# A change to a kernel

A Trainium2 kernel in raw Bass. Each change is traced through the code before it is run; then its result is given, and at the end why.

## The inputs

From the reference program:

~~~python
kernel_name = 'mk_gnn_preln_d4_gnn_r8_5c6352'
~~~

The reference program's inputs, by name, type and shape:

~~~text
x: float32 [3750, 256]
src: int32 [63750]
dst: int32 [63750]
edge_attr_64: float32 [63750, 64]
edge_type_8: int32 [63750]
L0_gnn_conv_weights: float32 [8, 4, 256, 64]
L0_gnn_attn_l: float32 [8, 4, 64]
L0_gnn_attn_r: float32 [8, 4, 64]
L0_gnn_h_bias: float32 [256]
L1_gnn_W: float32 [256, 10]
L1_gnn_bias: float32 [10]
L1_gnn_cluster_emb: float32 [10, 256]
L2_gnn_eps: float32 []
L2_gnn_ee_w1: float32 [64, 256]
L2_gnn_ee_b1: float32 [256]
L2_gnn_ee_w2: float32 [256, 256]
L2_gnn_ee_b2: float32 [256]
L2_gnn_w1: float32 [256, 1024]
L2_gnn_b1: float32 [1024]
L2_gnn_g1: float32 [1024]
L2_gnn_be1: float32 [1024]
L2_gnn_w2: float32 [1024, 1024]
L2_gnn_b2: float32 [1024]
L2_gnn_g2: float32 [1024]
L2_gnn_be2: float32 [1024]
L2_gnn_w3: float32 [1024, 256]
L2_gnn_b3: float32 [256]
L2_gnn_bn_g: float32 [256]
L2_gnn_bn_b: float32 [256]
L3_gnn_gamma: float32 [256]
L3_gnn_beta: float32 [256]
L3_gnn_W_l: float32 [256, 256]
L3_gnn_b_l: float32 [256]
L3_gnn_W_r: float32 [256, 256]
~~~

## The kernel

This version passes the check below. Parts that the changes do not touch are left out, as marked.

~~~python
from contextlib import ExitStack
import concourse.bass as bass
from concourse import mybir
P = 128
F32 = mybir.dt.float32
BF16 = mybir.dt.bfloat16
I32 = mybir.dt.int32
ALU = mybir.AluOpType
ACT = mybir.ActivationFunctionType
AX = mybir.AxisListType.X
DVE = mybir.EngineType.DVE
PE = mybir.EngineType.PE
BIG = 1e30
LN_EPS = 1e-5
class Steps:
    def __init__(self, eng, sem):
        self.eng, self.sem, self.n, self.u, self.per = eng, sem, 0, None, 0
    def __call__(self, ins):
        self.n += 1
        ins.then_inc(self.sem, 1)
        self.eng.wait_ge(self.sem, self.n if self.u is None else self.u * self.per + self.n)
    def enter(self, u, per):
        self.u, self.per, self.first = u, per, self.n
    def leave(self, trips):
        assert self.n - self.first == self.per, (self.n - self.first, self.per)
        self.n, self.u = self.first + trips * self.per, None
def gnn(nc, x, src, dst, edge_attr, edge_type, conv_w, attn_l, attn_r, h_bias, gcn_w, gcn_b, cluster,
        eps, ee_w1, ee_b1, ee_w2, ee_b2, w1, b1, g1, be1, w2, b2, g2, be2, w3, b3, bn_g, bn_b,
        gamma, beta, w_l, b_l, w_r, out):
    N, D = x.shape
    E = src.shape[0]
    R, H, _, DH = conv_w.shape
    RH = R * H
    K = gcn_w.shape[1]
    HID = w1.shape[1]
    ED = edge_attr.shape[1]
    KH = HID // P
    NT = -(-N // P)
    NJ = NT // 2
    NTAIL = N - (NT - 1) * P
    NPAD = NT * P
    LB, LT = 4, 125
    T = LB * LT
    IT = T // 10
    IL = IT // 2
    EFULL = E // P
    ETAIL = E - EFULL * P
    AW = NPAD + 40
    assert D == 2 * P and R * D == 2048 and NT % 2 == 0 and AW >= N + P and T * P >= E and EFULL == T - 2
    RW = D + H
    NB = 20
    NS = T // NB
    HB_ = H * NB
    assert NS * NB == T and R * RW * 2 + 4096 <= 8256
    PAD_DST = 8000.0
    feat_d = nc.dram_tensor("feat_d", (NPAD, R * RW), F32).ap()
    y_d = nc.dram_tensor("y_d", (NPAD, K), F32).ap()
    h2_d = nc.dram_tensor("h2_d", (NPAD, D), F32).ap()
    AD = 512 + NPAD
    TR = T - 1
    a_d = nc.dram_tensor("a_d", (NPAD, AD), BF16).ap()
    rel_d = nc.dram_tensor("rel_d", (T * P,), BF16).ap()
    with ExitStack() as ctx:
        def sb(name, shape, dt=F32):
            return ctx.enter_context(nc.sbuf_tensor(name, shape, dt))
        def sem(name):
            return ctx.enter_context(nc.semaphore(name))
        PS = ctx.enter_context(nc.psum_tensor("PS", [P, 8, 512], F32))
        X = sb("X", [P, NT, D])
        SUMS = sb("SUMS", [P, 5, AW])
        SL = sb("SL", [P, 10, D])
        OHB = sb("OHB", [P, 1280])
        AL = sb("AL", [P, 2048])
        BG = sb("BG", [P, 15872])
        DREL = sb("DREL", [P, T + 5])
        IDXST = sb("IDXST", [P, T], I32)
        IDXS = sb("IDXS", [P, T], I32)
        BASE = sb("BASE", [1, T], I32)
        VAL = sb("VAL", [P, T], BF16)
        IDENT = sb("IDENT", [P, P])
        IOTA = sb("IOTA", [P, P])
        IOTP = sb("IOTP", [P, 2])
        EPSC = sb("EPSC", [P, 1])
        W1A = sb("W1A", [ED + 1, D])
        EW2 = sb("EW2", [P, 2, D])
        GW = sb("GW", [P, 2, K])
        CE = sb("CE", [K, D])
        CW = sb("CW", [P, K])
        GB = sb("GB", [P, K])
        STAT = sb("STAT", [P, 2, 12])
        XST = sb("XST", [P, NT, 6])
        MV = sb("MV", [P, NT, 2])
        RS = sb("RS", [P, NT])
        NBI = sb("NBI", [P, NT])
        DG = sb("DG", [P, NT])
        COL = sb("COL", [P, 16])
        COL8 = sb("COL8", [P, 4, KH])
        SM = sb("SM", [P, 2, 8])
        YM = sb("YM", [P, 2, 8])
        QC = sb("QC", [LT, 4, LB])
        QI = sb("QI", [LT, 2, LB], I32)
        ONES = sb("ONES", [P, P])
        ACC, HS = SUMS[:, 0:3, :], SUMS[:, 3:5, :]
        AG = SUMS[:, 1:3, :]
        DEG = SUMS[:, 0, :]
        B2C, B1C, CSUM, CB2, SC2 = COL[:, 0:2], COL[:, 2:4], COL[:, 4:6], COL[:, 6:8], COL[:, 8:9]
        ACF = ACC.rearrange("p a n -> p (a n)")
        HSF = HS.rearrange("p a n -> p (a n)")
        SLF = SL[:, :, :].rearrange("p a n -> p (a n)")
        WALL = ACF[:, 0:4096].rearrange("p (c n) -> p c n", c=2)
        ATT = ACF[:, 4096:8192].rearrange("p (i n) -> p i n", i=2)
        STAGE = ACF[:, 4096:4096 + 2 * R * RW].rearrange("p (i r n) -> p i r n", i=2, r=R)
        D80 = ACF[0:HB_, 8256:8256 + NS * P].bitcast(I32).rearrange("p (b e) -> p b e", e=P)
        TF, STF = (HSF[0:LT, 5280 + 512 * i:5792 + 512 * i] for i in range(2))
        RELQ = HSF[0:LT, 6304:6560].bitcast(BF16)
        KFR, KBR, JNR = (HSF[0:1, 5280 + 264 * i:5544 + 264 * i].bitcast(BF16)[:, 0:NS * (NB + 1)]
                         .rearrange("o (b k) -> o b k", b=NS) for i in range(3))
        DI, SI, TI = (SLF[0:LT, 512 * i:512 * i + 512].bitcast(I32) for i in range(3))
        DF, SF = (SLF[0:LT, 1536 + 512 * i:2048 + 512 * i] for i in range(2))
        RELF = SLF[0:LT, 0:512]
        TM = HSF[:, 0:T * R].rearrange("p (t r) -> p t r", r=R)
        OHT = HSF[:, 4000:5280].bitcast(BF16).rearrange("p (h q e) -> p h q e", h=2, q=2)
        ELS = HSF[:, 6560:6560 + NT * RH].rearrange("p (t r) -> p t r", r=RH)
        CONT = SLF[0:HB_, 0:1614].bitcast(BF16)[:, 0:NS * (P + 1)].rearrange("p (b e) -> p b e", b=NS)
        HB = SLF[:, 1664:1664 + D]
        EXT = SLF[:, 1920:1920 + 2 * NB * (H + 1)].rearrange("p (i k c) -> p i k c", i=2, k=NB)
        SEL = SLF[0:HB_, 2120:2504].rearrange("p (c n) -> p c n", c=3)
        ET = HSF[:, 0:HB_]
        FS, MX, GX = (HSF[0:HB_, 128 + P * i:256 + P * i] for i in range(3))
        ARG, EXS = HSF[0:HB_, 512:513 + P], HSF[0:HB_, 704:705 + P]
        SFR, SBR, KF4, KB4 = (HSF[0:1, 896 + 128 * i:896 + 128 * i + H * (NB + 1)] for i in range(4))
        CFB = HSF[0:1, 1408:1408 + 2 * HB_].rearrange("o (i n) -> o i n", i=2)
        RDN = HSF[:, 1600:1600 + NT * H].rearrange("p (t h) -> p t h", h=H)
        KEY, MULT = HSF[:, 1760:1760 + T], HSF[:, 2260:2260 + T]
        ZRO = HSF[:, 2816:2816 + AD // 4].bitcast(BF16)
        TCOL = HSF[:, 4000:4000 + T]
        IDXA = HSF[:, 4500:4500 + T].bitcast(I32)
        SAME = HSF[:, 5000:5128].bitcast(BF16).rearrange("p (i n) -> p i n", i=2)
        BROW = OHB[0:1, 320:320 + T]
        RING = BG[:, 0:3 * NB * RW].rearrange("p (i k n) -> p i k n", i=3, k=NB)
        HT = BG[:, 0:2 * NPAD].rearrange("p (c n) -> p c n", c=2)
        SA = BG[:, 2 * NPAD:15872]
        RB = SA[:, 6144:6784].bitcast(BF16).rearrange("p (h e) -> p h e", h=2)
        QR = SA[0:1, 6784:6784 + T].bitcast(I32)
        TMP = OHB[:, 0:10 * RH].rearrange("p (h n) -> p h n", h=2)
        ER = SA[:, 2048:2048 + NT * RH]
        ERB = SA[:, 3200:3200 + (NT + 1) * 3 * RH // 2].bitcast(BF16)
        AW_ = SA[:, 3072:3200].rearrange("p (c n) -> p c n", c=2)
        JR, WR, KR, LR = (BG[0:1, 512 * i:512 * i + T + 1] for i in range(4))
        HTR = BG[:, 15360:15872].rearrange("p (i c n) -> p i c n", i=2, c=2)
        CSR = AL[:, D:2 * D].rearrange("p (c n) -> p c n", c=2)
        OH = OHB[:, :].rearrange("p (k n) -> p k n", k=10)
        EA = AL[:, 0:320].rearrange("p (k n) -> p k n", k=5)
        EAT = AL[0:ED + 1, 320:960].rearrange("p (k n) -> p k n", k=5)
        Y = AL[:, 960:960 + NT * K].rearrange("p (t k) -> p t k", k=K)
        HM = [BG[:, 15104:15616], AL[:, 1260:1772], BG[:, 15616:15872]]
        Z = AL[:, 1260:1260 + NT * K].rearrange("p (t k) -> p t k", k=K)
        ZM = AL[:, 1560:1560 + NT]
# ... lines 159 to 161 left out
        BR = [BG[:, 13312:14336], BG[:, 12288:13312]]
        SLOTS = [SL, BG[:, 10240:12800].rearrange("p (k n) -> p k n", k=10)]
        STRS = [SLF[0:K, 0:20 * P], BG[0:K, 10240:10240 + 10 * P]]
        B3R, GNR, BNR = (BG[:, 14336 + D * i:14336 + D * (i + 1)] for i in range(3))
        ZR = AL[:, :].rearrange("p (i n) -> p i n", i=2)
        H1T = SLF[:, 0:2048].rearrange("p (i c n) -> p i c n", i=2, c=KH)
        HIN = OHB[:, 0:512].rearrange("p (i c n) -> p i c n", i=2, c=2)
        H2R = OHB[:, 512:1024].rearrange("p (i n) -> p i n", i=2)
        WRAW = HSF[:, 0:1024].rearrange("p (w o n) -> p w o n", w=2, o=2)
        WLR = HSF[:, 1024:2048].rearrange("p (w c n) -> p w c n", w=2, c=2)
        HALL = BG[:, 0:NT * D].rearrange("p (t n) -> p t n", n=D)
        VB = OHB[:, 0:1024].rearrange("p (c n) -> p c n", c=2)
        AR = [(SLF[:, 512 * k:512 * k + 512] if k < 5 else AL[:, 512 * k - 2560:512 * k - 2048]).bitcast(BF16)
              for k in range(7)]
        AF = [BG[:, 7680 + 1024 * k:8704 + 1024 * k] for k in range(7)]
        GROUPS = [(1024 * g, min(1024, AD - 1024 * g)) for g in range(-(-AD // 1024))]
        GMR, BTR, BLR = (HSF[:, 2048 + D * i:2048 + D * (i + 1)] for i in range(3))
        S = {}
        def s(name):
            if name not in S:
                S[name] = sem(name)
            return S[name]
        AGG_BANKS = [0, 1, 3, 7]
        gath = [sem(f"gathered{k}") for k in range(4)]
        rows_in = [sem(f"rows_in{k}") for k in range(3)]
        PE_MARKS = {n: i + 1 for i, n in enumerate((
            "cw_ps", "base_ps", "f0_den", "n1_ps", "cb2_ps", "f1_tp", "w3_ps"))}
        DVE_MARKS = {n: i + 1 for i, n in enumerate((
# ... lines 190 to 193 left out
        before = [16 * IT] * 2 + [16 * NJ] * 4 + [2 * 16 * 2 * IT]
        PS_E = PS[0:HB_, 2, 0:P]
        PS_IOTA = PS[:, 2, P:2 * P]
        PS_FIRST, PS_LAST = (PS[0:1, 4, i * H * (NB + 1):(i + 1) * H * (NB + 1)] for i in range(2))
        PS_CARRY = PS[0:HB_, 5, 0:2]
        PS_EX = PS[:, 6, 0:HB_]
        PS_RESC = PS[:, 6, 128:131]
        def gathered(eng, g, w, b, h):
            eng.wait_ge(gath[2 * b + h], 5 * 16 * (IL * (g - 2) + w + 1))
        def sum_bank(g, t):
            return AGG_BANKS[t % 4]
        def oh_count(g, u, h):
            return (2 * IT + 1) * (g - 1) + 2 * u + h + 1
        def mine(eng, ins, name, value):
            ins.then_inc(s(name), 1)
            eng.wait_ge(s(name), value)
# ... lines 210 to 222 left out
        def ring_size(l):
            return 20 if l == 2 else 10
        def ring(l, t):
            k = t % ring_size(l)
            return SLOTS[k // 10][:, k % 10, :]
        def bc(ap, shape):
            return ap.broadcast_to(shape)
        def rows(d, t):
            return d[bass.ds(t * P, P), :]
        block = ctx.enter_context(nc.Block())
        @block.sync
        def _(sp):
            def load(dst_ap, src_ap, name):
                sp.dma_start(dst_ap, src_ap).then_inc(s(name), 16)
            def row(ap, n):
                return ap.partition_broadcast(n)
            sp.wait_ge(s("edge_pads"), 4)
            for a, t in ((dst, DI), (src, SI), (edge_type, TI)):
                v = t.rearrange("t (b e) -> t b e", b=LB)
# ... lines 242 to 245 left out
            for h in range(H):
                nb = (NS - 1) * NB
                k = EFULL - nb
                load(D80[h * NB:(h + 1) * NB, 0:NS - 1, :], dst[0:nb * P].rearrange("(b t e) -> t b e", b=NS - 1, e=P), "dst_in")
                load(D80[h * NB:h * NB + k, NS - 1, :], dst[nb * P:EFULL * P].rearrange("(t e) -> t e", e=P), "dst_in")
                load(D80[h * NB + k:h * NB + k + 1, NS - 1, 0:ETAIL], dst[EFULL * P:E].rearrange("(o e) -> o e", o=1),
                     "dst_in")
            load(X[:, 0:NT - 1, :], x[0:(NT - 1) * P, :].rearrange("(t p) d -> p t d", p=P), "x_in")
            sp.wait_ge(s("x_tail_zero"), 1)
            load(X[0:NTAIL, NT - 1, :], x[(NT - 1) * P:N, :], "x_in")
            for c in range(2):
                load(WALL[:, c, :].rearrange("p (r d) -> p r d", r=RH),
                     conv_w.rearrange("r h i d -> i (r h) d")[c * P:(c + 1) * P], "conv_in")
            load(ATT[:, 0, :], row(attn_l.rearrange("r h d -> (r h d)"), P), "conv_in")
            load(ATT[:, 1, :], row(attn_r.rearrange("r h d -> (r h d)"), P), "conv_in")
            with nc.allow_non_contiguous_dma(reason="small weight columns"):
                load(W1A[0:ED, :], ee_w1, "small_in")
                load(W1A[ED:ED + 1, :], ee_b1.rearrange("(o n) -> o n", o=1), "small_in")
                load(EW2[:, :, :], ee_w2.rearrange("(c p) n -> p c n", p=P), "small_in")
                load(GW[:, :, :], gcn_w.rearrange("(c p) n -> p c n", p=P), "small_in")
                load(CE[:, :], cluster, "small_in")
                load(GB[:, :], row(gcn_b, P), "small_in")
                load(B2C, ee_b2.rearrange("(c p) -> p c", p=P), "small_in")
                load(B1C, ee_b1.rearrange("(c p) -> p c", p=P), "small_in")
                load(SC2, eps.partition_broadcast(P), "small_in")
                for c in range(2):
                    load(ZR[:, 0, c * K:(c + 1) * K], cluster.rearrange("k (c p) -> c p k", p=P)[c], "small_in")
                for i, a in enumerate((g1, be1, g2, be2)):
                    load(COL8[:, i, :], a.rearrange("(c p) -> p c", p=P), "small_in")
            sp.wait_ge(s("dve_mark"), DVE_MARKS["relq_ready"])
            load(rel_d.rearrange("(b t e) -> t b e", b=LB, e=P), RELQ.rearrange("t (b e) -> t b e", b=LB), "rel_out")
            sp.wait_ge(s("n0_tp"), NT)
            load(HB, row(h_bias, P), "hb_in")
            sp.wait_ge(s("rel_out"), 16)
            with sp.Fori(0, IT) as u:
                for h in range(2):
                    sp.wait_ge(s("oht_ready"), 2 * u + h + 1)
                    load(RB[:, h, :], rel_d[bass.ds((10 * u + 5 * h) * P, 5 * P)].partition_broadcast(P), f"rb_in{h}")
            sp.wait_ge(s("zero_ready"), 1)
            for t in range(NT):
                sp.wait_ge(s("agg_ps"), 20 + 15 * t)
                load(rows(a_d, t).rearrange("p (a n) -> p a n", a=2), bc(ZRO.unsqueeze(1), [P, 2, AD // 2]), "a_zero")
            sp.wait_ge(s("dve_mark"), DVE_MARKS["y_ready"])
            load(y_d.rearrange("(t p) k -> p t k", p=P), Y, "y_out")
            load(W1S, w1.rearrange("(c p) n -> p c n", p=P), "mlp_in")
            load(W2S, w2.rearrange("(c p) n -> p c n", p=P), "mlp_in")
            for t, a in ((BR[0], b1), (B3R, b3), (GNR, bn_g), (BNR, bn_b)):
                load(t, row(a, P), "mlp_in")
            ea_even = edge_attr[0:EFULL * P, :].rearrange("(v q p) f -> p v q f", q=2, p=P)
            def edge_rows(par, u, last):
                sp.wait_ge(s("ea_used"), IT * par + u + 1)
                load(EA[:, 0:4, :], ea_even[:, bass.ds(5 * u, 4), par, :], "ea_in")
                if not last:
                    load(EA[:, 4:5, :], ea_even[:, bass.ds(5 * u + 4, 1), par, :], "ea_in")
                elif par == 0:
                    load(EA[0:ETAIL, 4, :], edge_attr[EFULL * P:E, :], "ea_in")
                else:
                    load(EA[:, 4, :], ea_even[:, 5 * u + 3, par, :], "ea_in")
            sp.wait_ge(s("f0_done"), NT)
            with sp.Fori(0, IT - 1) as u:
                edge_rows(0, u, False)
            edge_rows(0, IT - 1, True)
            for q in range(NT // 5):
                sp.wait_ge(s("n2_hr"), 5 * q + 5)
                k = 5 * q % 10
                load(h2_d[5 * q * P:5 * (q + 1) * P, :].rearrange("(t p) d -> p t d", p=P),
                     SLOTS[q // 2 % 2][:, k:k + 5, :], f"h2_out{min(q, 2)}")
            with sp.Fori(0, IT - 1) as u:
                edge_rows(1, u, False)
            edge_rows(1, IT - 1, True)
            sp.wait_ge(s("agg_ps"), 3 * T + 20)
            load(BR[1], row(b2, P), "mlp_late")
            load(W3S, w3.rearrange("(c p) n -> p c n", p=P), "mlp_late")
            for j in pairs(sp):
                for i in range(2):
                    sp.wait_ge(s(f"h2r_free{i}"), j + 1)
                    load(H2R[:, i, :], rows(h2_d, 2 * j + i), f"h2r_in{i}")
            for i in range(2):
                sp.wait_ge(s(f"m_y{i}"), NJ)
            for w, a in ((0, w_l), (1, w_r)):
                load(WRAW[:, w, :, :], a.rearrange("(o p) n -> p o n", p=P), "l3_in")
            for t, a in ((GMR, gamma), (BTR, beta), (BLR, b_l)):
                load(t, row(a, P), "l3_in")
            for i in range(2):
                sp.wait_ge(s(f"h2r_free{i}"), NJ + 1)
            sp.wait_ge(s("a_set"), 16 * TR)
            for g, (c0, w) in enumerate(GROUPS):
                for t in range(NT):
                    n = NT * g + t
                    if n >= len(AR):
                        sp.wait_ge(s("a_cast"), n - len(AR) + 1)
                    sp.dma_start(AR[n % len(AR)][:, 0:w], a_d[t * P:(t + 1) * P, c0:c0 + w])                        .then_inc(landed[n % len(AR)], 16)
            for q in range(NT // 5):
                sp.wait_ge(s("o_ready"), 5 * q + 5)
                n = 5 if q < NT // 5 - 1 else 4
                load(out[5 * q * P:(5 * q + n) * P, :].rearrange("(t p) d -> p t d", p=P), X[:, 5 * q:5 * q + n, :], "out")
            load(out[(NT - 1) * P:N, :], X[0:NTAIL, NT - 1, :], "out")
            sp.wait_ge(s("out"), 16 * (NT // 5 + 1))
            for i in range(2):
                sp.wait_ge(s(f"stage_out{i}"), 16 * NJ)
            sp.wait_ge(s("y_out"), 16)
        @block.gpsimd
        def _(pool):
            step = Steps(pool, s("pool_steps"))
            step(pool.memset(IDENT[:, :], 0.0))
            pool.affine_select(out=IDENT[:, :], in_=IDENT[:, :], compare_op=ALU.not_equal, fill=1.0, base=0,
                               pattern=[[-1, P]], channel_multiplier=1).then_inc(s("const_ready"), 1)
            pool.iota(IOTA[:, :], pattern=[[1, P]], base=0, channel_multiplier=0,
                      allow_small_or_imprecise_dtypes=True).then_inc(s("const_ready"), 1)
            pool.iota(IOTP[:, :], pattern=[[P, 2]], base=0, channel_multiplier=1,
                      allow_small_or_imprecise_dtypes=True).then_inc(s("const_ready"), 1)
            def gather(g, table, width):
                for t in range(T):
                    if t % 5 == 0:
                        pool.wait_ge(s("agg_ps"), T * (g - 1) + t + 5)
                    pool.indirect_dma_start(
                        SLOTS[t // 10 % 2][:, t % 10, 0:width], None, table,
                        bass.IndirectOffsetOnAxis(ap=IDXS[:, t:t + 1], axis=0),
                    ).then_inc(gath[t // 5 % 4], 16)
            def gather_feat(table):
                for t in range(T):
                    if t % 5 == 0 and t >= 3 * NB:
                        pool.wait_ge(s("agg_ps"), t - 3 * NB + 5 + 20)
                    pool.indirect_dma_start(
                        RING[:, t // NB % 3, t % NB, :], None, table,
                        bass.IndirectOffsetOnAxis(ap=IDXST[:, t:t + 1], axis=0),
                    ).then_inc(rows_in[t // NB % 3], 16)
            pool.wait_ge(s("n0_tp"), NT)
            step(pool.memset(SEL, 0.0))
            step(pool.affine_select(out=SEL[:, 0, :], in_=SEL[:, 0, :], compare_op=ALU.not_equal, fill=1.0, base=NB,
                                    pattern=[[-NB, P]], channel_multiplier=1))
            for c in range(2):
                v = SEL[:, 1 + c, :].rearrange("p (h n) -> p h n", h=2)
                step(pool.affine_select(out=v, in_=v, compare_op=ALU.not_equal, fill=1.0, base=-2 * NB * c,
                                        pattern=[[-NB, 2], [0, DH]], channel_multiplier=1))
            pool.memset(EXT, 1.0).then_inc(s("sel_ready"), 1)
            pool.wait_ge(s("dve_mark"), DVE_MARKS["er_all"])
            step(pool.iota(TCOL, pattern=[[1, T]], base=0, channel_multiplier=0, allow_small_or_imprecise_dtypes=True))
            pool.memset(ZRO, 0.0).then_inc(s("zero_ready"), 1)
            pool.wait_ge(s("idx_ready"), 2)
            for i in range(2):
                pool.wait_ge(s(f"stage_out{i}"), 16 * NJ)
            gather_feat(feat_d.rearrange("n (r d) -> (n r) d", r=R))
            pool.wait_ge(s("y_out"), 16)
            gather(2, y_d, K)
            pool.wait_ge(s("h2_out0"), 16)
            pool.wait_ge(s("h2_out1"), 16)
            pool.wait_ge(s("h2_out2"), 16 * (NT // 5 - 2))
            pool.wait_ge(s("n2_tp"), NT)
            gather(3, h2_d, D)
            pool.wait_ge(s("a_zero"), 16 * NT)
            pool.wait_ge(s("dve_mark"), DVE_MARKS["adj_ready"])
            for t in range(TR):
                pool.indirect_dma_start(
                    a_d.rearrange("n (w o) -> (n w) o", o=1), bass.IndirectOffsetOnAxis(ap=IDXST[:, t:t + 1], axis=0),
                    VAL[:, t:t + 1], None,
                ).then_inc(s("a_set"), 16)
            for i in range(2):
                pool.wait_ge(s(f"m_y{i}"), NJ)
                pool.wait_ge(s(f"m_hin{i}"), NJ)
            pool.memset(AG, 0.0).then_inc(s("acc_zero"), 1)
        @block.scalar
        def _(act):
            step = Steps(act, s("act_steps"))
            def rstd(l):
                act.wait_ge(s("norm_stats"), l + 1)
                act.activation(RS[:, :], MV[:, :, 1], ACT.Sqrt, bias=EPSC[:, 0:1]).then_inc(s("norm_sqrt"), 1)
                act.wait_ge(s("norm_scale"), l + 1)
            def norm_ring(l):
                rstd(l)
                n = ring_size(l)
                for t in range(NT):
                    if t >= n:
                        act.wait_ge(s(("n0_tp", "n1_used", "n2_tp")[l]), t - n + 1)
                    if l == 2 and t >= n and t % 5 == 0:
                        act.wait_ge(s(f"h2_out{(t - n) // 5}"), 16)
                    act.activation(ring(l, t), X[:, t, :], ACT.Relu, scale=RS[:, t:t + 1],
                                   bias=NBI[:, t:t + 1]).then_inc(s(f"n{l}_hr"), 1)
            norm_ring(0)
            act.wait_ge(s("small_in"), 16 * 15)
            act.activation(B1C, B1C, ACT.Relu).then_inc(s("b1_relu"), 1)
            act.wait_ge(s("elr_done"), 2 * 4)
            for t in range(NT):
                i = t % 2
                if t >= 2:
                    act.wait_ge(s(f"stage_out{i}"), 16 * (t // 2))
                act.activation(STAGE[:, i, :, D:RW], ELS[:, t, :].rearrange("p (r h) -> p r h", r=R),
                               ACT.Copy).then_inc(s("tab_el"), 1)
                for q in range(4):
                    act.wait_ge(s("tab_ps"), 4 * t + q + 1)
                    act.activation(STAGE[:, i, 2 * q:2 * q + 2, 0:D], PS[:, 4 + q, :].rearrange("p (r n) -> p r n", r=2),
                                   ACT.Copy).then_inc(s("tab_free"), 1)
                act.wait_ge(s("tab_free"), 4 * t + 8)
                act.wait_ge(s("tab_el"), t + 1)
                act.dma_start(rows(feat_d, t), STAGE[:, i, :, :].rearrange("p r n -> p (r n)")).then_inc(s(f"stage_out{i}"), 16)
            for i in range(2):
                act.wait_ge(s(f"stage_out{i}"), 16 * NJ)
            act.wait_ge(s("cont_ready"), 1)
            act.activation(ACF, bc(EPSC[:, 0:1], [P, 3 * AW]), ACT.Copy, scale=0.0).then_inc(s("acc_zero"), 1)
            def soft_exp(b):
                act.wait_ge(s("e_shift"), b + 1)
                act.activation(EXS, ARG, ACT.Exp).then_inc(s("e_exp"), 1)
            def soft_take(b):
                act.wait_ge(s("ex_ps"), b + 1)
                act.activation(EXT[:, b % 2, :, 1:H + 1].rearrange("p k h -> p h k"),
                               PS_EX.rearrange("p (h k) -> p h k", h=H), ACT.Copy).then_inc(s("ex_sb"), 1)
            act.wait_ge(s("sel_ready"), 1)
            soft_exp(0)
            soft_take(0)
            for b in range(NS):
                act.wait_ge(s("ex_sb"), b + 1)
                for k in range(NB):
                    if b + 1 < NS and k == 13:
                        soft_exp(b + 1)
                    for q in range(H):
                        v = RING[:, b % 3, k, q * DH:(q + 1) * DH]
                        last = act.activation(v, v, ACT.Copy, scale=EXT[:, b % 2, k, 1 + q:2 + q])
                    last.then_inc(s("msg_ready"), 1)
                    if b + 1 < NS and k == 18:
                        soft_take(b + 1)
            for c in range(8):
                act.wait_ge(s("deg_ps"), c + 1)
                n = min(512, AW - 512 * c)
                act.activation(DEG[:, 512 * c:512 * c + n], PS[:, 4 + c % 4, 0:n], ACT.Copy).then_inc(s("deg_sb"), 1)
            act.wait_ge(s("dve_mark"), DVE_MARKS["dg_in"])
            act.activation(DG[:, :], DG[:, :], ACT.Sqrt, bias=1.0).then_inc(s("dg_sqrt"), 1)
            norm_ring(1)
            def edge_hidden(par):
                with act.Fori(0, IT) as u:
                    n = IT * par + u
                    act.wait_ge(s("ea_used"), n + 2)
                    act.activation(EAT[0:ED, 0:4, :], PS[0:ED, 2, :].rearrange("p (k n) -> p k n", k=4), ACT.Copy)
                    act.activation(EAT[0:ED, 4, :], PS[0:ED, 6, D:D + P], ACT.Copy).then_inc(s("ea_t"), 1)
                    for q in range(3):
                        act.wait_ge(s("hid_ps"), 3 * n + q + 1)
                        act.activation(HM[q], PS[:, 4 + q, 0:512 if q < 2 else D], ACT.Relu).then_inc(s("hid_ready"), 1)
            edge_hidden(0)
            act.wait_ge(s("dve_mark"), DVE_MARKS["z_shift"])
            act.activation(Z, Z, ACT.Exp).then_inc(s("z_exp"), 1)
            act.wait_ge(s("dve_mark"), DVE_MARKS["z_soft"])
            for q in range(-(-NT // 4)):
                n = min(4, NT - 4 * q)
# ... lines 488 to 492 left out
            def hidden_norm(i, j, l):
                n = 2 * j + l + 1
                act.wait_ge(s(f"m_var{i}"), n)
                act.activation(SM[:, i, 2:3], SM[:, i, 1:2], ACT.Sqrt, bias=EPSC[:, 0:1]).then_inc(s(f"m_sqrt{i}"), 1)
                act.wait_ge(s(f"m_scale{i}"), n)
                act.activation(ZR[:, i, :], ZR[:, i, :], ACT.Identity, scale=SM[:, i, 3:4],
                               bias=SM[:, i, 4:5]).then_inc(s(f"m_z{i}"), 1)
            def hidden_relu(i, j, l):
                act.wait_ge(s(f"m_t{i}"), 2 * j + l + 1)
                for c in range(KH):
                    last = act.activation(H1T[:, i, c, :], PS[:, 4 + 2 * i + c // 4, (c % 4) * P:(c % 4 + 1) * P],
                                          ACT.Relu, scale=COL8[:, 2 * l, c:c + 1], bias=COL8[:, 2 * l + 1, c:c + 1])
                last.then_inc(s(f"m_h{i}"), 1)
# ... lines 506 to 532 left out
            def adjacent_cast(g, t):
                n, w = NT * g + t, GROUPS[g][1]
                k = n % len(AR)
                act.wait_ge(landed[k], before[k] + 16 * (n // len(AR) + 1))
                if n >= len(AF):
                    act.wait_ge(s("a_used"), n - len(AF) + 1)
                act.activation(AF[n % len(AF)][:, 0:w], AR[k][:, 0:w], ACT.Copy).then_inc(s("a_cast"), 1)
            def self_columns(t):
                act.wait_ge(s("n3_tp"), t + 1)
                if t >= 2:
                    act.wait_ge(s("n3_ps"), t - 1)
                act.activation(HTR[:, t % 2, :, :].rearrange("p c n -> p (c n)"), PS[:, 4 + t % 2, 0:D],
                               ACT.Copy).then_inc(s("n3_ht"), 1)
            for t in range(2):
                adjacent_cast(0, t)
            for t in range(NT):
                self_columns(t)
                if t + 2 < NT:
                    adjacent_cast(0, t + 2)
            for g in range(1, len(GROUPS)):
                for t in range(NT):
                    adjacent_cast(g, t)
        @block.tensor
        def _(pe):
            def turn(out_ap, in_ap, k):
                return pe.transpose(out_ap, in_ap, IDENT[0:k, 0:k])
            pe.sem_inc(s("agg_ps"), 20)
            pe.wait_ge(s("const_ready"), 3)
            pe.wait_ge(s("dve_mark"), DVE_MARKS["prep_ready"])
# ... lines 562 to 572 left out
            def turn_ring(l, t):
                pe.wait_ge(s(f"n{l}_hr"), t + 1)
                if t >= 4:
                    pe.wait_ge(s(f"n{l}_ht"), t - 3)
                turn(PS[:, t % 4, 0:P], ring(l, t)[:, 0:P], P)
                turn(PS[:, t % 4, P:D], ring(l, t)[:, P:D], P).then_inc(s(f"n{l}_tp"), 1)
# ... lines 579 to 594 left out
            def table_part(t, q):
                pe.wait_ge(s("tab_free"), 4 * t + q + 1)
                for c in range(2):
                    last = pe.matmul(PS[:, 4 + q, :], HT[:, c, t * P:(t + 1) * P], WALL[:, c, q * 512:(q + 1) * 512],
                                     start=(c == 0), stop=(c == 1))
                last.then_inc(s("tab_ps"), 1)
            def er_half(u, h, qs):
                pe.wait_ge(s("oht_ready"), 2 * u + h + 3)
                pe.wait_ge(s("er_done"), 2 * u + h + 1)
                for k in range(5):
                    o = PS[:, h, k * 3 * RH:(k + 1) * 3 * RH]
                    q = qs[5 * h + k]
                    pe.matmul(o, OHT[:, h, 0, k * P:(k + 1) * P], ERB[:, bass.ds(q, 3 * RH)], start=True, stop=False)
                    last = pe.matmul(o, OHT[:, h, 1, k * P:(k + 1) * P], ERB[:, bass.ds(q + 3 * RH, 3 * RH)],
                                     start=False, stop=True)
                last.then_inc(s("er_ps"), 1)
# ... lines 611 to 625 left out
            def soft_turn(b):
                pe.wait_ge(s("e_in"), b + 1)
                turn(PS_E, ET, P).then_inc(s("e_ps"), 1)
            def soft_ends(b):
                pe.wait_ge(s("m_local"), b + 1)
                ident = IDENT[0:HB_, 0:HB_].rearrange("p (h k) -> p h k", h=H)
                pe.matmul(PS_FIRST.rearrange("o (h k) -> o h k", h=H)[:, :, 0:NB], MX[:, 0:1], ident, is_transpose=True,
                          start=True, stop=True)
                pe.matmul(PS_LAST.rearrange("o (h k) -> o h k", h=H)[:, :, 1:NB + 1], MX[:, P - 1:P], ident,
                          is_transpose=True, start=True, stop=True).then_inc(s("ends_ps"), 1)
            def soft_carry(b):
                pe.wait_ge(s("carry"), b + 1)
                for i in range(2):
                    last = turn(PS_CARRY[:, i:i + 1], CFB[:, i, :], 1)
                last.then_inc(s("carry_ps"), 1)
            def soft_back(b):
                pe.wait_ge(s("e_exp"), b + 1)
                turn(PS_EX, EXS[:, 0:P], HB_)
                pe.matmul(PS_RESC[:, 0:1], SEL[:, 0, :], EXS[:, P:P + 1], start=True, stop=False)
                pe.matmul(PS_RESC[:, 0:1], IDENT[0:1, :], ONES[0:1, 0:1], start=False, stop=True)
                for c in range(1, 3):
                    last = pe.matmul(PS_RESC[:, c:c + 1], SEL[:, c, :], EXS[:, P:P + 1], start=True, stop=True)
                last.then_inc(s("ex_ps"), 1)
            def gat_sum(b, k):
# ... lines 650 to 658 left out
                for c in range(2):
                    last = pe.matmul(PS[:, bank, (c + 1) * P:(c + 2) * P], RING[:, b % 3, k, c * P:(c + 1) * P],
                                     OH[:, k % 10, :], start=True, stop=True)
                turn(PS[:, bank, 3 * P:4 * P], bc(KEY[:, n:n + 1], [P, P]), P).then_inc(s("agg_ps"), 1)
            pe.wait_ge(s("sel_ready"), 1)
            for part in (soft_turn, soft_ends, soft_carry, soft_back):
                part(0)
            pe.wait_ge(s("dve_mark"), DVE_MARKS["gat_start"])
            SOFT_PE = {2: soft_turn, 5: soft_ends, 8: soft_carry, 15: soft_back}
# ... lines 668 to 672 left out
            def edge_sums(g, par=None, beside=None):
                def hidden_sum(v, k, bank):
                    kk = k // 2
                    pe.wait_ge(s("hid_ready"), 3 * v + kk // 2 + 1)
                    for c in range(2):
                        o = (kk % 2) * D + c * P
                        last = pe.matmul(PS[:, bank, D + c * P:D + (c + 1) * P], HM[kk // 2][:, o:o + P],
                                         OH[:, k, :], start=True, stop=True)
                    return last
                def agg(w, b, k):
# ... lines 683 to 698 left out
                    if par is not None and k % 2 == par:
                        last = hidden_sum(IT * par + u, k, bank)
                    last.then_inc(s("agg_ps"), 1)
                def net_turn(v, after):
                    pe.wait_ge(s("ea_in"), 32 * (v + 1))
                    if after:
                        pe.wait_ge(s("hid_ready"), 3 * v)
                    pe.nop(nofuse=True)
                    for kk in range(5):
                        o = PS[0:ED, 2, kk * P:(kk + 1) * P] if kk < 4 else PS[0:ED, 6, D:D + P]
                        last = turn(o, EA[:, kk, :], P)
                    last.then_inc(s("ea_used"), 1)
                def hidden(v, q):
                    pe.wait_ge(s("ea_t"), v + 1)
                    for kk in range(2 * q, min(2 * q + 2, 5)):
                        last = pe.matmul(PS[:, 4 + q, (kk % 2) * D:(kk % 2 + 1) * D], EAT[:, kk, :], W1A[:, :],
                                         start=True, stop=True)
                    last.then_inc(s("hid_ps"), 1)
                NEXT_HIDDEN = {4: 0, 7: 1, 9: 2}
                def step_pair(w, end, beside=()):
                    for b in range(2):
                        for k in range(10):
                            agg(w, b, k)
                            if (b, k) in beside:
                                beside[b, k](w)
                            if par is not None and not (end and b == 1):
                                v = IT * par + 2 * w + b + 1
                                if k == 1:
                                    net_turn(v, True)
                                if k in NEXT_HIDDEN:
                                    hidden(v, NEXT_HIDDEN[k])
# ... lines 730 to 734 left out
                if beside:
                    with pe.Fori(0, NJ) as w:
                        step_pair(w, False, beside)
                with pe.Fori(first, IL - 1) as w:
                    step_pair(w, False)
                step_pair(IL - 1, True)
            pe.wait_ge(s("added"), T + 10)
            for t in range(NT):
# ... lines 743 to 780 left out
            NQ = -(-NT // 4)
# ... lines 782 to 802 left out
            def edge_part(i, j):
                for f in range(2):
                    for c in range(2):
                        last = pe.matmul(PS[:, 2 * i, f * P:(f + 1) * P], EW2[:, c, f * P:(f + 1) * P],
                                         HS[:, c, bass.ds((2 * j + i) * P, P)], start=(c == 0), stop=(c == 1))
                last.then_inc(s(f"m_ee{i}"), 1)
            def dense(i, lhs, w, banks, width, to):
                kc = w.shape[1]
                for q in banks:
                    for c in range(kc):
                        last = pe.matmul(PS[:, to + q, 0:width], lhs[:, i, c, :], w[:, c, q * width:(q + 1) * width],
                                         start=(c == 0), stop=(c == kc - 1))
                return last
            def dense1(i, j):
                pe.wait_ge(s(f"m_hin{i}"), j + 1)
                dense(i, HIN, W1S, range(2), 512, 2 * i).then_inc(s(f"m_ps{i}"), 1)
            def dense2(i, j, q):
                pe.wait_ge(s(f"m_h{i}"), 2 * j + 1)
                last = dense(i, H1T, W2S, [q], 512, 2 * i)
                if q == 1:
                    last.then_inc(s(f"m_ps{i}"), 1)
            def dense3(i, j):
                pe.wait_ge(s(f"m_h{i}"), 2 * j + 2)
                dense(i, H1T, W3S, [0], D, 4 + 2 * i).then_inc(s(f"m_y{i}"), 1)
            def turn_hidden(i, j, l):
                pe.wait_ge(s(f"m_z{i}"), 2 * j + l + 1)
                if l == 0:
                    pe.wait_ge(s(f"m_out{i}"), j + 1)
                for c in range(KH):
                    last = turn(PS[:, 4 + 2 * i + c // 4, (c % 4) * P:(c % 4 + 1) * P], ZR[:, i, c * P:(c + 1) * P], P)
                last.then_inc(s(f"m_t{i}"), 1)
# ... lines 834 to 866 left out
            def self_turn(t):
                pe.wait_ge(s("h3_rows"), t // 5 + 1)
                if t >= 2:
                    pe.wait_ge(s("n3_ht"), t - 1)
                for c in range(2):
                    last = turn(PS[:, 4 + t % 2, c * P:(c + 1) * P], HALL[:, t, c * P:(c + 1) * P], P)
                last.then_inc(s("n3_tp"), 1)
            def self_product(t):
                pe.wait_ge(s("n3_ht"), t + 1)
                if t >= 2:
                    pe.wait_ge(s("n3_done"), t - 1)
                for c in range(2):
                    last = pe.matmul(PS[:, 6 + t % 2, 0:D], HTR[:, t % 2, c, :], WLR[:, 1, c, :],
                                     start=(c == 0), stop=(c == 1))
                last.then_inc(s("n3_ps"), 1)
            def adjacent(g, t):
                n, w = NT * g + t, GROUPS[g][1]
                if g >= 1 and t == 0:
                    pe.wait_ge(s("d_free"), g - 1)
                    pe.wait_ge(s("n3_done"), NT)
                pe.wait_ge(s("a_cast"), n + 1)
                for c in range(2):
                    for o in range(0, w, 512):
                        m = min(512, w - o)
                        last = pe.matmul(PS[:, 4 * (g % 2) + 2 * c + o // 512, 0:m], HALL[:, t, c * P:(c + 1) * P],
                                         AF[n % len(AF)][:, o:o + m], start=(t == 0), stop=(t == NT - 1))
                last.then_inc(s("a_used"), 1)
            for t in range(NT):
                self_turn(t)
                adjacent(0, t)
                self_product(t)
            for g in range(1, len(GROUPS)):
                for t in range(NT):
                    adjacent(g, t)
            pe.wait_ge(s("d_free"), len(GROUPS))
            for t in range(NT):
                pe.wait_ge(s("o_mean"), t // 5 + 1)
# ... lines 904 to 910 left out
        def _(dve):
# ... lines 912 to 954 left out
            def row_stats(of=X, ready=None):
                for t in range(NT):
                    if ready:
                        dve.wait_ge(s(ready), t + 1)
                    last = dve.bn_stats(XST[:, t, :], of[:, t, :])
                step(last)
                row_means()
            def row_means():
                for t in range(NT):
                    last = dve.bn_aggr(MV[:, t, :], XST[:, t, :])
                step(last)
            def norm_scale(l):
                dve.engine_nop().then_inc(s("norm_stats"), 1)
                dve.wait_ge(s("norm_sqrt"), l + 1)
                step(dve.reciprocal(RS[:, :], RS[:, :]))
                stt(out=NBI[:, :], in0=MV[:, :, 0], scalar=-1.0, in1=RS[:, :], op0=ALU.mult, op1=ALU.mult)\
                    .then_inc(s("norm_scale"), 1)
# ... lines 972 to 984 left out
            def take_turned(l, t):
                dve.wait_ge(s(f"n{l}_tp"), t + 1)
                cp(HT[:, :, t * P:(t + 1) * P], PS[:, t % 4, 0:D].rearrange("p (c n) -> p c n", c=2))\
                    .then_inc(s(f"n{l}_ht"), 1)
# ... lines 989 to 1012 left out
            def dst_one_hot(u, h):
                dve.wait_ge(s(f"rb_in{h}"), 16 * (u + 1))
                mine(dve, tt(OHT[:, h, :, :], bc(RB[:, h, :].unsqueeze(1), [P, 2, 5 * P]),
                             bc(PS[:, 2, 0:2].unsqueeze(2), [P, 2, 5 * P]), ALU.is_equal), "oht_ready", 2 * u + h + 3)
# ... lines 1017 to 1063 left out
            def soft_in(b):
                dve.wait_ge(rows_in[b % 3], 16 * NB * (b // 3 + 1))
                step(tt(ET.rearrange("p (h k) -> p k h", h=H), RING[:, b % 3, :, D:RW],
                        AL[:, H * NB * b:H * NB * (b + 1)].rearrange("p (k h) -> p k h", h=H), ALU.add))
                stt(out=ET, in0=ET, scalar=0.2, in1=ET, op0=ALU.mult, op1=ALU.max).then_inc(s("e_in"), 1)
                step(cp(h3(KF4), bc(KFR[:, b:b + 1, :], [1, H, NB + 1])))
                step(cp(h3(KB4), bc(KBR[:, b:b + 1, :], [1, H, NB + 1])))
            def onward(out, mask, v):
                return dve.tensor_tensor_scan(out, mask[:, 0:P], v, -BIG, ALU.add, ALU.max)
            def back(out, mask, v):
                return dve.tensor_tensor_scan(out[:, ::-1], mask[:, 1:P + 1][:, ::-1], v[:, ::-1], -BIG, ALU.add, ALU.max)
            def soft_local(b):
                dve.wait_ge(s("e_ps"), b + 1)
                step(onward(FS, CONT[:, b, :], PS_E))
                back(MX, CONT[:, b, :], FS).then_inc(s("m_local"), 1)
            def soft_rows(b):
                dve.wait_ge(s("ends_ps"), b + 1)
                if b > 0:
                    step(cp(h3(PS_LAST)[:, :, 0:1], h3(SFR)[:, :, NB:NB + 1]))
                step(dve.tensor_tensor_scan(SFR, KF4, PS_LAST, -BIG, ALU.add, ALU.max))
                step(dve.tensor_tensor_scan(SBR[:, ::-1], KB4[:, ::-1], PS_FIRST[:, ::-1], -BIG, ALU.add, ALU.max))
                step(tt(h3(CFB[:, 0, :]), h3(SFR)[:, :, 0:NB], bc(JNR[:, b:b + 1, 0:NB], [1, H, NB]), ALU.add))
                tt(h3(CFB[:, 1, :]), h3(SBR)[:, :, 1:NB + 1], bc(JNR[:, b:b + 1, 1:NB + 1], [1, H, NB]),
                   ALU.add).then_inc(s("carry"), 1)
            def soft_shift(b):
                dve.wait_ge(s("carry_ps"), b + 1)
                step(tt(MX[:, 0:1], MX[:, 0:1], PS_CARRY[:, 0:1], ALU.max))
                step(onward(GX, CONT[:, b, :], MX))
                step(tt(GX[:, P - 1:P], GX[:, P - 1:P], PS_CARRY[:, 1:2], ALU.max))
                step(back(MX, CONT[:, b, :], GX))
                step(tt(ARG[:, P:P + 1], PS_CARRY[:, 0:1], MX[:, 0:1], ALU.subtract))
                tt(ARG[:, 0:P], PS_E, MX, ALU.subtract).then_inc(s("e_shift"), 1)
            def gat_one_hot(n):
                k = slice(5 * (n % 2), 5 * (n % 2) + 5)
                mine(dve, tt(OH[:, k, :], bc(PS_IOTA.unsqueeze(1), [P, 5, P]),
                             bc(DREL[:, 5 * n:5 * n + 5].unsqueeze(2), [P, 5, P]), ALU.is_equal), "oh_ready", n + 1)
# ... lines 1100 to 1104 left out
            SOFT_DVE = {0: soft_in, 3: soft_local, 6: soft_rows, 9: soft_shift}
            for b in range(NS):
# ... lines 1107 to 1109 left out
                for k in range(NB):
# ... lines 1111 to 1118 left out
                    if b + 1 < NS and k in SOFT_DVE:
                        SOFT_DVE[k](b + 1)
                    dve.wait_ge(s("agg_ps"), n + 21)
                    a = SUMS[:, 0:3, bass.ds(base[k], P)]
                    add = tt(a, a, PS[:, AGG_BANKS[n % 4], 0:3 * P].rearrange("p (a n) -> p a n", a=3), ALU.add)
# ... lines 1124 to 1130 left out
            def edge_adds(g, par=None, beside=None):
                def one_hot(u, h):
                    k = slice(5 * (h % 2), 5 * (h % 2) + 5)
                    mine(dve, tt(OH[:, k, :], bc(IOTA[:, :].unsqueeze(1), [P, 5, P]),
                                 bc(DREL[:, bass.ds(10 * u + 5 * h, 5)].unsqueeze(2), [P, 5, P]), ALU.is_equal),
                         "oh_ready", oh_count(g, u, h))
                def add(base, bank, part, first, planes, o):
                    a = SUMS[0:part, first:first + planes, bass.ds(base, P)]
                    v = PS[0:part, bank, o:o + planes * P].rearrange("p (a n) -> p a n", a=planes)
                    return tt(a, a, v, ALU.add)
                def step_pair(w, beside=()):
                    for b in range(2):
# ... lines 1143 to 1147 left out
                        for k in range(10):
                            n = T * (g - 1) + 10 * u + k
                            bank = sum_bank(g, 10 * b + k)
                            hid = par is not None and k % 2 == par
                            dve.wait_ge(s("agg_ps"), n + 21)
                            dve.wait_ge(s("added"), n + 10)
                            if g == 2:
# ... lines 1155 to 1165 left out
                if beside:
                    with dve.Fori(0, NJ) as w:
                        step_pair(w, beside)
                with dve.Fori(NJ if beside else 0, IL) as w:
                    step_pair(w)
                dve.wait_ge(s("added"), T * g + 10)
# ... lines 1172 to 1248 left out
            def scalars(m, i, name, n):
                dve.wait_ge(s(name), n)
                step(dve.reciprocal(m[:, i, 3:4], m[:, i, 2:3]))
                return stt(out=m[:, i, 4:5], in0=m[:, i, 0:1], scalar=-1.0, in1=m[:, i, 3:4],
                           op0=ALU.mult, op1=ALU.mult)
            def dense_in(i, j):
                dve.wait_ge(s(f"m_ee{i}"), j + 1)
                mine(dve, tt(HIN[:, i, :, :], AG[:, :, bass.ds((2 * j + i) * P, P)],
                             PS[:, 2 * i, 0:D].rearrange("p (c n) -> p c n", c=2), ALU.add), f"m_hin{i}", j + 1)
            def hidden_stats(i, j, l):
                n = 2 * j + l + 1
                dve.wait_ge(s(f"m_ps{i}"), n)
                step(tt(ZR[:, i, :], PS[:, 2 * i:2 * i + 2, :].rearrange("p a n -> p (a n)"), BR[l], ALU.add))
                dve.nop(nofuse=True)
                dve.bn_stats(STAT[:, i, 0:6], ZR[:, i, 0:512])
                step(dve.bn_stats(STAT[:, i, 6:12], ZR[:, i, 512:1024]))
                dve.nop(nofuse=True)
                mine(dve, dve.bn_aggr(SM[:, i, 0:2], STAT[:, i, 0:12]), f"m_var{i}", n)
                mine(dve, scalars(SM, i, f"m_sqrt{i}", n), f"m_scale{i}", n)
# ... lines 1268 to 1283 left out
            def mean_factor(j):
                a = SUMS[:, 0:1, bass.ds(2 * j * P, 2 * P)]
                step(ts(a, a, 1.0, None, ALU.max))
                dve.nop(nofuse=True)
                step(dve.reciprocal(a, a))
            def dense_pair(j, more):
                hidden_stats(1, j, 0)
                mean_factor(j)
                hidden_stats(0, j, 1)
                if more:
                    dense_in(0, j + 1)
                hidden_stats(1, j, 1)
                if more:
                    hidden_stats(0, j + 1, 0)
                    dense_in(1, j + 1)
                dense_out(0, j)
                dense_out(1, j)
# ... lines 1301 to 1316 left out
            def h3_rows(q):
                dve.wait_ge(s("n3_z"), 5 * q + 5)
                v = HALL[:, 5 * q:5 * q + 5, :]
                step(tt(v, v, bc(GMR.unsqueeze(1), [P, 5, D]), ALU.mult))
                step(tt(v, v, bc(BTR.unsqueeze(1), [P, 5, D]), ALU.add))
                mine(dve, ts(v, v, 0.0, None, ALU.max), "h3_rows", q + 1)
            def self_add(t):
                dve.wait_ge(s("n3_ps"), t + 1)
                mine(dve, tt(X[:, t, :], X[:, t, :], PS[:, 6 + t % 2, 0:D], ALU.add), "n3_done", t + 1)
                step(tt(X[:, t, :], X[:, t, :], BLR, ALU.add))
# ... lines 1327 to 1334 left out
            for g, (c0, w) in enumerate(GROUPS):
                dve.wait_ge(s("a_used"), NT * (g + 1))
                v = PS[:, 4 * (g % 2):4 * (g % 2) + 4, :].rearrange("p (c a) n -> p c (a n)", c=2)
                if g == 0:
# ... lines 1339 to 1341 left out
                    for b in range(NS):
# ... lines 1343 to 1345 left out
                        for k in range(NB):
                            n = NB * b + k
                            if n < TR:
                                a = AG[:, :, bass.ds(base[k], 1)]
                                step(tt(a, a, VB[:, :, n:n + 1], ALU.add))
# ... lines 1351 to 1362 left out
_INS = ['x', 'src', 'dst', 'edge_attr_64', 'edge_type_8', 'L0_gnn_conv_weights', 'L0_gnn_attn_l', 'L0_gnn_attn_r',
# ... lines 1364 to 1367 left out
_OUTS = [((3750, 256), 'float32')]
def kernel(**inputs):
# ... lines 1370 to 1375 left out
    for name in _INS:
        a = _np.ascontiguousarray(inputs[name]).reshape(_np.shape(inputs[name]) or (1,))
        arrays[f"in_{name}_dram"] = a
        args.append(nc.dram_tensor(f"in_{name}_dram", a.shape, _mybir.dt.from_np(a.dtype), kind="ExternalInput").ap())
    for i, (shape, dtype) in enumerate(_OUTS):
        dt = _mybir.dt.from_np(_np.dtype(dtype))
        args.append(nc.dram_tensor(f"out_{i}_dram", shape, dt, kind="ExternalOutput").ap())
    gnn(nc, *args)
    r = _run(nc, [arrays], core_ids=[0])
    got = tuple(r.results[0][f"out_{i}_dram"] for i in range(len(_OUTS)))
    return got[0]
~~~

## The check

Each version is built for the chip and then run in the instruction-level simulator with its race detector on. The run must end, and the outputs must be finite and agree with the reference within bounds. A version can fail by a data race, a semaphore race, a deadlock, NaN or inf, wrong values, a read of memory that it has not written, or a refusal by the build. The simulator fills memory that was never written with NaN and refuses most reads of bytes that still belong to an earlier tile.

## Change 1, to the kernel above

~~~diff
--- before.py
+++ after.py
@@ -396,6 +396,8 @@
             pool.wait_ge(s("a_zero"), 16 * NT)
             pool.wait_ge(s("dve_mark"), DVE_MARKS["adj_ready"])
             for t in range(TR):
+                if t >= 3:
+                    pool.wait_ge(s("a_set"), 16 * (t - 2))
                 pool.indirect_dma_start(
                     a_d.rearrange("n (w o) -> (n w) o", o=1), bass.IndirectOffsetOnAxis(ap=IDXST[:, t:t + 1], axis=0),
                     VAL[:, t:t + 1], None,
~~~

### Trace

1. The diff has one hunk, in the `block.gpsimd` body, in the adjacency scatter loop `for t in range(TR)`. Before each scatter with t >= 3 it adds `pool.wait_ge(s("a_set"), 16 * (t - 2))`. It touches semaphore `a_set` only. No buffer, bank, shape or index changes.

2. Sizes: LB = 4 and LT = 125 give T = 500, so TR = T - 1 = 499. The scatters are t = 0..498, each with `.then_inc(s("a_set"), 16)`. The final count is 7984, and the sync engine waits for `16 * TR` = 7984.

3. Can the new wait hang? At t = 3 the wait is for 16 and scatters 0, 1, 2 are issued, worth 48. At t = 250 it is for 3968 against 250 issued, worth 4000. At t = 498 it is for 7936 against 7968. The target never exceeds what has been issued, and those scatters depend on nothing later in the Pool stream. The preceding waits `a_zero` and `adj_ready` are unchanged. No deadlock arises: each wait is always two DMAs below the issued total.

4. Is the wait legal and isolated? It is a plain wait on the queue that issues the DMAs. The printed incrementer of `a_set` is this loop, and the other printed waiter is the sync engine's full count. No operand changes, so there is nothing new for the build to refuse.

5. Which increments can satisfy the wait? At t = 3, scatters 0, 1 and 2 may all be in flight, with nothing printed between their issues. The Trainium skill's DMA page says that a DMA's semaphore is raised by sixteen engines finishing independently, one each. The value 16 can therefore be scatter 0 complete, or some increments from each of scatters 0, 1 and 2. Nothing makes it name scatter 0.

6. Could the Pool queue order those increments? The same page says that two DMAs through the same engine are not ordered in completion, that nothing orders DMAs across the sixteen engines, and that DMAs in flight sharing one semaphore can let an intermediate wait pass before the earlier one has landed. It asks for one semaphore per in-flight slot. Issue order on Pool does not fix which increments meet the wait.

7. Does the ambiguity fade later? At t = 4 the target is 32, with 64 issued. Passing the t = 3 wait proved only a count of 16, with scatters 0..2 possibly partial, and scatter 3 is now also in flight. At t = 250 the target is 3968 with 4000 issued, so 32 increments may still be missing, spread over any recent scatters. The margin stays at two whole DMAs. The wait is ambiguous on all 496 trips from t = 3 to t = 498.

8. Do other waits on shared DMA counters have this form? `rows_in` is waited at `16 * NB * (b // 3 + 1)`. Its ring has three semaphores, and the next block on one is issued only after `agg_ps` shows the old rows used, so the target is everything issued so far. `gath` uses four semaphores in groups of five, with targets in multiples of `5 * 16`. `stage_out{i}` waits for `16 * (t // 2)`, exactly what that parity has issued. `h2_out` is split into three names, the first two with one DMA each, and the third waited at its whole total. `landed` has one semaphore per AR slot. Each is a full count, while the new wait is a partial one.

9. Does the ambiguity corrupt data? The wait only throttles issue. VAL and IDXST are read, not rewritten, inside the loop, and a_d is read back only after `sp.wait_ge(s("a_set"), 16 * TR)`, a full total. That line closes the read-back. Values would therefore be right, and no new data access is unordered. The `acc_zero` memset after the loop keeps its `m_y` and `m_hin` waits.

10. The left-out parts (agg, dense_out, step_pair and others) hold other waits. None can order the increments of scatters issued back to back in this printed Pool loop.

11. Weighing: deadlock, wrong values and build refusal close in steps 3, 4 and 9. What stays is a wait that increments of several in-flight DMAs can meet, present on every schedule from t = 3. The check counts that as a semaphore race, even though the final results would be intact. The forecast is a semaphore race at `pool.wait_ge(s("a_set"), 16 * (t - 2))`, first at t = 3.

Verdict before the run: it fails with a semaphore race (chance of passing: 6 in 100).

### Result

The version failed with a semaphore race.

~~~text
SemaphoreRace: Pool (I-5506) waits for semaphore $143 a_set >= 16, which can be met by Pool (I-5497) (incremented it to 16) and also by Pool (I-5503) (incremented it to 48): on hardware the wait may pass after either.
~~~

## Trying a fix

Step 5 found this fault: Pool's wait I-5506 is the t = 3 wait for 16 on `a_set`. The message gives I-5497 raising it to 16 and I-5503 to 48, the range of the three scatters in flight. A repair must wait for everything issued.

~~~diff
--- before.py
+++ after.py
@@ -397,6 +397,6 @@
             pool.wait_ge(s("dve_mark"), DVE_MARKS["adj_ready"])
             for t in range(TR):
-                if t >= 3:
-                    pool.wait_ge(s("a_set"), 16 * (t - 2))
+                if t >= 3 and t % 3 == 0:
+                    pool.wait_ge(s("a_set"), 16 * t)
                 pool.indirect_dma_start(
                     a_d.rearrange("n (w o) -> (n w) o", o=1), bass.IndirectOffsetOnAxis(ap=IDXST[:, t:t + 1], axis=0),
~~~

At t = 3, 6, ..., 498 exactly t scatters are issued, worth 16 * t, so each wait needs all of them complete and later increments follow it. No target exceeds the issued count. Scatter t still starts only after scatter t - 3 completes, with at most three in flight, now in batches. The final 7984 and the sync wait stay unchanged. No new semaphore is needed, so only a hidden second fault remains as a small risk. Chance of passing: 96 in 100.

The patched version passed the check.

The run confirms that full-count waits on `a_set` remove the race, though the patched version was not run on a chip. The fault is cured, but with more order than the change asked for: at t = 3 the wait also covers scatters 1 and 2, where the change asked only for scatter 0. The limit of three in flight stays; the rolling overlap across each boundary of three is given up. The sentence before the patch that a repair must wait for everything issued is too strict: three semaphores taken in turn by `t % 3`, each waited at the full count issued on it, would keep the rolling window, with the sync engine then waiting for the totals of all three. The printed code shows no other place to mend.

## Why change 1 failed

The deciding rule is that a wait below the total issued names no particular DMA when the DMAs that raise its semaphore, those it counts and those it does not, can all be in flight together. The Trainium skill's DMA page gives the ground for it: each of the sixteen engines raises the count independently. Before the change, the only printed wait on `a_set` was the sync engine's for the full `16 * TR`.

On a chip the wait could pass early, but it guards no buffer: VAL and IDXST are only read in the loop, and a_d is read after the full total. By the code, only the checker objects; not run on a chip.

The trace in hindsight. Steps 5 and 6 decided it, and the counts in steps 3 and 7 hold: 16 against 48, 3968 against 4000, 7936 against 7968, and 496 trips from t = 3 to t = 498.

Step 8 rests partly on left-out lines: the definition of `landed` and the callers of `gathered`. Step 9's view that values stay right in the failing version is supported by the code but not by a run, since the check stopped at the race. The patched version passed, which shows right values only with its own waits.

To carry over. When a throttle wait is added to a loop of DMAs, compare its target with the total already issued on that semaphore. If the target is lower while those DMAs can be in flight together, either wait for the full total at intervals, or give each in-flight slot its own semaphore where the window has to roll, even where the wait guards no data.
